# A change to a kernel

A Trainium2 kernel in raw Bass. Each change is traced through the code before it is run; then its result is given, and at the end why.

## The inputs

The reference program's inputs, by name, type and shape:

~~~text
L0_attn_x: float32 [2, 1024, 128]
L0_attn_w_down_q: float32 [64, 128]
L0_attn_w_down_kv: float32 [64, 128]
L0_attn_w_up_q: float32 [1024, 64]
L0_attn_w_up_k: float32 [1024, 64]
L0_attn_w_up_v: float32 [1024, 64]
L0_attn_w_out: float32 [128, 1024]
L0_attn_ln_scale: float32 [128]
L0_attn_ln_bias: float32 [128]
L0_ffn_gate_w: float32 [128, 8]
L0_ffn_gate_b: float32 [8]
L0_ffn_w1: float32 [8, 128, 512]
L0_ffn_b1: float32 [8, 512]
L0_ffn_w2: float32 [8, 512, 128]
L0_ffn_b2: float32 [8, 128]
L0_c: float32 [2, 128]
L0_wmod: float32 [128, 768]
~~~

## The kernel

This version passes the check below. Parts that the changes do not touch are left out, as marked.

~~~python
from contextlib import ExitStack
import numpy as np
import concourse.bass as bass
from concourse import mybir
ALU = mybir.AluOpType
ACT = mybir.ActivationFunctionType
AX = mybir.AxisListType
F32 = mybir.dt.float32
F32R = mybir.dt.float32r
I32 = mybir.dt.int32
P = 128
B, S, D = 2, 1024, 128
H, DH, LAT = 16, 64, 64
NT = B * S // P
TB = S // P
HP = H // 2
NPAIR = B * HP
HALF = 512
# ... lines 19 to 22 left out
E, F = 8, 512
NSL = TB + E - 1
GS = 3
NG = B * NSL // GS
# ... lines 27 to 33 stand in the diff
WIDE_UNITS = [(1, 0), (0, 0), (1, 1), (0, 1)]
def ge(eng, sem, value):
    if value > 0:
        eng.wait_ge(sem, value)
def build(nc, t, out):
    ctx = ExitStack()
    with ctx:
        def sb(name, shape, dt=F32):
            return ctx.enter_context(nc.sbuf_tensor(name, shape, dt))
        def pb(name, shape=(P, HALF), dt=F32):
            return ctx.enter_context(nc.psum_tensor(name, list(shape), dt))
# ... lines 45 to 51 stand in the diff
        ck = sb("ck", [P, B * S], F32R)
        c_all = sb("c_all", [P, NT, LAT])
        ident = sb("ident", [P, P])
        ones = sb("ones", [P, 64])
        wmod_sb = sb("wmod_sb", [P, 6 * D])
        wd_sb = sb("wd_sb", [P, 2, 2 * LAT])
        c_col = sb("c_col", [P, B])
        c_e = sb("c_e", [P, 3, B])
        c_rep = sb("c_rep", [P, B, P])
        mod = sb("mod", [P, B, 6, D])
        lns = sb("lns", [P, 2])
        bst = sb("bst", [P, NT, 6])
        mv = sb("mv", [P, NT, 2])
        sd = sb("sd", [P, 2, NT])
        shift = sb("shift", [P, TB])
        big = sb("big", [P, 2 * S + FOLD + 4 * P + HALF + 6 * HALF + 2 * HALF])
        at = [0]
        def part(size):
            at[0] += size
            return big[:, at[0] - size:at[0]]
        rot = part(2 * S).rearrange("p (a n) -> p a n", a=2)
        w_first = part(FOLD)
        wu = part(4 * P).rearrange("p (w a c) -> p w a c", w=2, a=2)
        tmp = part(HALF)
        acc = part(6 * HALF).rearrange("p (b h n) -> p b h n", b=3, h=2)
        rr = part(2 * HALF).rearrange("p (a n) -> p a n", a=2)
# ... lines 78 to 82 left out
        q_hi = sb("q_hi", [P, 3, S], F32R)
        q_lo = sb("q_lo", [P, 3, S], F32R)
        k_hi = sb("k_hi", [P, 3, S], F32R)
        k_lo = sb("k_lo", [P, 3, S], F32R)
        hi_of, lo_of = (q_hi, k_hi), (q_lo, k_lo)
        one_row = sb("one_row", [P, P], F32R)
        neg_row = sb("neg_row", [P, 2, S], F32R)
        probs = sb("probs", [P, 4, 2, HALF])
        mx = sb("mx", [P, 2, 2, TB])
        nm = sb("nm", [P, 2, 2, 4], F32R)
        den = sb("den", [P, HALF])
        denc = sb("denc", [P, 2, 2, 4])
        rc = sb("rc", [P, 2, 2, 4])
        rc_col = sb("rc_col", [P, 2, 8])
# ... lines 97 to 108 stand in the diff
        wo_sb = p_flat[0:64, 0:H * D].rearrange("p (h d) -> p h d", h=H)
        g_tmp, g_abs = [probs[:, 2 + n, 0, :].rearrange("p (b m d) -> p b m d", b=B, m=2) for n in range(2)]
# ... lines 111 to 131 stand in the diff
        rev = sb("rev", [P, E])
        thr = sb("thr", [P, TB])
        tix = sb("tix", [P, NSL])
        again = sb("again", [P, E * TB])
        rs = sb("rs", [P, 12, TB])
        cn = sb("cn", [P, 6, E])
# ... lines 138 to 143 stand in the diff
        ps_o = pb("ps_o")
        ps_x = pb("ps_x")
        signals = {
            "cond_exp": "exp(-c) is there (scalar)",
            "cond_wide": "silu(c) as equal columns (vector)",
            "mod_product": "a part of the modulations is in PSUM (tensor)",
            "mod_copied": "and in SBUF (scalar)",
            "mod_scales": "1 is added to the scales (vector)",
            "gates": "the gates are kept away from zero (vector)",
            "residual": "a batch's x has its gated first block input (gpsimd)",
            "g_product": "half of the folded output weights is in PSUM (tensor)",
            "g_copied": "and in SBUF (scalar)",
            "g_gated": "one batch's, times its gate (gpsimd)",
            "var_ready": "variances of a batch's tokens, before the attention (vector)",
            "dev_ready": "their roots (scalar)",
            "inv_ready": "the inverse roots of batch 1's and its shifts (vector)",
            "norm0": "batch 0's x is normalised (vector)",
            "norm1": "batch 1's x is normalised (scalar)",
            "modulated": "a step of batch 1's modulation (gpsimd)",
            "tile_norm": "a tile's second normalisation, batch 0 (vector)",
            "tile_norm_1": "the same for batch 1 (scalar)",
            "features_T": "four tiles transposed (tensor)",
            "features": "and scaled and biased in SBUF (scalar)",
            "latent_product": "a part of the latents (tensor)",
            "latent_hi": "its upper bits (scalar)",
            "latent_lo": "its lower bits (batch 0: vector, batch 1: gpsimd)",
            "latent_copied": "batch 1: the whole of it is in SBUF (scalar)",
            "value_product": "a batch's latents with tokens on partitions (tensor)",
# ... lines 172 to 174 left out
            "pool_step": "gpsimd's steps that read each other",
            "vector_step": "vector's steps that read each other",
            "weights_split": "a step of the split of a pair's up projections (gpsimd)",
# ... lines 178 to 187 left out
            "max_product": "both heads' scores of 128 queries for the maxima (tensor)",
            "max_reduced": "their rows' maxima (vector)",
            "max_row": "both heads' maxima of half the queries, negated (vector)",
            "scores": "both heads' scores of a step, less the maximum (tensor)",
            "probs": "their probabilities (scalar)",
            "sums": "values times a step's probabilities, both heads (tensor)",
            "added": "a step is in the sums of probabilities (gpsimd)",
            "den_product": "a pair's denominators; half of the last pair's (tensor)",
            "den_read": "and read (scalar)",
            "den_columns": "half of the last pair's, queries on partitions (tensor)",
            "inverses": "denominators inverted (vector)",
            "sums_copied": "latent sums of half a pair are in SBUF (scalar)",
            "divided": "and divided (vector)",
            "out_product": "half a pair's share of the output (tensor)",
            "out_added": "and added to x (vector)",
            "var2_ready": "variances of batch 0's sums, then of batch 1's by halves (vector)",
            "inv2_step": "a step of batch 0's inverse roots (gpsimd)",
            "inv2_ready": "the inverse roots, batch 0's with their shifts (gpsimd)",
            "norm2_rows": "batch 0's sums normalised (scalar)",
            "norm2_scaled": "and scaled (gpsimd)",
            "norm2": "second block input: batch 0's (gpsimd), then batch 1's by halves (vector)",
            "norm2_T": "half of it transposed (tensor)",
            "norm2_features": "and in SBUF (scalar)",
            "logit_product": "a batch's logits (tensor)",
            "logits": "biased, less their maximum (vector)",
            "logit_exp": "their exponentials (scalar)",
            "counts": "running counts of the experts' tokens (vector)",
            "counts_before": "summed over partitions (tensor)",
            "weighted": "a batch's tokens times their score (vector)",
            "slots": "first a batch's slots, then its tiles' experts (vector)",
            "slots_T": "a tile of slots transposed (tensor)",
            "slots_in": "and in SBUF (scalar, then vector)",
            "hidden_product": "a tile's hidden layer (tensor)",
# ... lines 221 to 227 stand in the diff
            sem(n) for n in ("c_in", "wmod_in", "lns_in", "down_in", "rot_in", "vo_in", "gatew_in")]
        x_in = [sem(f"x_in{b}") for b in range(B)]
        up_in = sem("up_in")
        row_placed = [sem(f"row_placed{n}") for n in range(2)]
        den_cols_in, inv_out, inv_in = sem("den_cols_in"), sem("inv_out"), sem("inv_in")
        zeros_out, scattered = sem("zeros_out"), sem("scattered")
# ... lines 234 to 242 stand in the diff
            return NSTEP * p + st + 1
        def n_add(p, st):
            half, kt = divmod(st, TB)
            return 2 * (TB - 1) * p + (TB - 1) * half + max(kt, 1)
        def wait_adds(eng, p, st):
            eng.wait_ge(s["added"], n_add(p, st))
        def n_part(p, half):
            return 2 * p + half + 1
# ... lines 251 to 254 left out
        def quarter(j):
            return slice(32 * j, 32 * j + 32)
# ... lines 257 to 266 left out
        def unit_columns(q, u):
            if q < 2:
                w, half = WIDE_UNITS[u]
                return w, slice(half * HALF, (half + 1) * HALF)
            w, quarter = UNITS[u]
            return w, slice(quarter * QUART, (quarter + 1) * QUART)
        def units_of_max(q, n):
            qt, kh = 4 * (n // TB) + n % TB // 2, n % 2
            if q < 2:
                need = [WIDE_UNITS.index((0, qt // 4)), WIDE_UNITS.index((1, kh))]
            else:
                need = [UNITS.index(x) for x in ((0, qt // 2), (1, 2 * kh), (1, 2 * kh + 1))]
            return n_unit(q, max(need))
        def max_tile(n):
# ... lines 281 to 287 stand in the diff
        V_BANK = [ps_m[:, 0, :], ps_m[:, 0, :]]
        U_BANKS = [(ps_s[:, 0, :], ps_s[:, 1, :]), (ps_s[:, 2, :], ps_s[:, 3, :]), (ps_m[:, 0, :], ps_m[:, 1, :]), (ps_o[:], ps_x[:])]
        def unit_banks(q, u):
            return U_BANKS[u] if q < 2 else (ps_x[:, 0:QUART], ps_x[:, QUART:HALF])
# ... lines 292 to 294 left out
        def max_banks(q, n):
            return ps_s[:, 2 * (n % 2):2 * (n % 2) + 2, :] if q == 0 else ps_m[:]
        @block.tensor
        def _(pe):
            pe.wait_ge(s["cond_wide"], 1)
            pe.wait_ge(wmod_in, 16)
            for b in range(B):
                for n in range(2):
                    nc.tensor.matmul(ps_s[:, 2 * b + n, 0:3 * D], c_rep[:, b, :], wmod_sb[:, n * 3 * D:(n + 1) * 3 * D],
                                     start=True, stop=True).then_inc(s["mod_product"], 1)
            def folded():
                pe.wait_ge(vo_in, 32)
                for n, bank in enumerate((ps_m[:, 1, :], ps_o[:])):
# ... lines 308 to 313 left out
            def transposed(g):
                for n in range(4):
                    pe.wait_ge(s["tile_norm_1" if g >= 2 else "tile_norm"], 4 * (g % 2) + n + 1)
                    ins = nc.tensor.transpose(T_BANK[g][:, n * P:(n + 1) * P], hn[:, 4 * g + n, :], ident[:])
# ... lines 318 to 363 left out
            def score(p, st):
# ... lines 365 to 372 left out
                if 0 < p < LAST and st in (11, 15):
                    pe.wait_ge(s["out_added"], n_part(p - 1, st == 15))
                if p == LAST and st == 13:
                    pe.wait_ge(s["out_added"], n_part(p - 1, 0))
# ... lines 377 to 418 left out
            def last_outputs(half):
                pe.wait_ge(s["sums_copied"], n_part(LAST, half))
                if half == 0:
                    pe.wait_ge(s["inverses"], n_den(LAST, 0))
                pe.wait_ge(s["out_added"], n_part(LAST, half) - 1)
# ... lines 424 to 429 left out
            def outputs(p, half, bank):
                pe.wait_ge(s["divided"], n_part(p, half))
                if p % HP == 0 and half == 0:
                    pe.wait_ge(s["g_gated"], p // HP + 1)
# ... lines 434 to 469 left out
            def h2_features(b, g):
                pe.wait_ge(s["norm2"], g + 2 if b else 1)
                bank = ps_m[:, g, :] if b else ps_x[:]
                if b == 0:
                    pe.wait_ge(*lowers(LAST))
                    ge(pe, s["norm2_features"], g)
                elif g == 0:
                    pe.wait_ge(s["inverses"], n_den(LAST, 1))
                for n in range(4):
                    ins = nc.tensor.transpose(bank[:, n * P:(n + 1) * P], h2[:, TB * b + 4 * g + n, :], ident[:])
                ins.then_inc(s["norm2_T"], 1)
            def logits(b):
                pe.wait_ge(s["norm2_features"], 2 * b + 2)
                for n in range(TB):
                    ins = nc.tensor.matmul(logit_bank[b][:, n * E:(n + 1) * E], h2T[:, n * P:(n + 1) * P], gw_sb[:],
                                           start=True, stop=True)
                ins.then_inc(s["logit_product"], 1)
# ... lines 487 to 491 left out
            for p in range(NPAIR):
                for g in range(NGRP):
# ... lines 494 to 516 left out
                    if p == LAST:
# ... lines 518 to 521 left out
                        if g == 1:
                            denominators(p - 1, ps_s[:, 2, :])
                        if g == 5:
                            outputs(p - 1, 0, ps_s[:, 3, :])
# ... lines 526 to 529 left out
                    elif p > 0:
                        if g in (0, 4, 6):
                            pe.wait_ge(s["probs"], n_step(p, 2 * g + 1))
                        if g == 0:
                            denominators(p - 1, ps_s[:, 2, :])
                        if g == 4:
                            outputs(p - 1, 0, ps_s[:, 3, :])
                        if g == 6:
                            outputs(p - 1, 1, ps_s[:, 3, :])
# ... lines 539 to 541 left out
            pv(LAST, NSTEP - 1)
            den_columns(1)
            def slots_T(i, k):
                g = i // GS
# ... lines 546 to 552 stand in the diff
                    pe.wait_ge(s["slots"], 2 * (k // (NA * GS)) + 2)
                    pe.wait_ge(weights_in, 16 * E)
                expert[k] = pe.value_load(eid[0:1, k:k + 1], min_val=0, max_val=E - 1)
                pe.wait_ge(s["slots_in"], k + 1)
                pe.wait_ge(expert_in[i], 16 * (k // (2 * GS) + 1))
                ge(pe, s["hidden"], k - 1)
                for c in range(4):
                    ins = nc.tensor.matmul(ps_s[:, i % 2, c * P:(c + 1) * P], w1_sb[i][:, c * P:(c + 1) * P], xT[i % 2],
                                           start=True, stop=True)
                ins.then_inc(s["hidden_product"], 1)
            def down_e(i, k):
                pe.wait_ge(s["hidden"], k + 1)
                ge(pe, s["y_copied"], k)
                for c in range(4):
                    ins = nc.tensor.matmul(ps_s[:, 3, 0:D], hid[i % 2][:, c * P:(c + 1) * P],
                                           w2_all[:, expert[k], c * P:(c + 1) * P], start=(c == 0), stop=(c == 3 and k >= NA * GS))
# ... lines 569 to 579 stand in the diff
                        down_e((i - 1) % (2 * GS), k0 + i - 1)
                    if i in between:
# ... lines 582 to 589 stand in the diff
            down_e(2 * GS - 1, NG * GS - 1)
        @block.scalar
        def _(act):
            act.wait_ge(c_in, 16)
            nc.scalar.activation(c_e[:, 0, :], c_col[:], ACT.Exp, scale=-1.0).then_inc(s["cond_exp"], 1)
            def root(n):
                act.wait_ge(s["var_ready"], n)
                ts = slice(0, TB) if n <= 2 else slice(TB, NT)
                nc.scalar.activation(sd[:, 1, ts], sd[:, 0, ts], ACT.Sqrt).then_inc(s["dev_ready"], 1)
            root(1)
            for n in range(4):
                act.wait_ge(s["mod_product"], n + 1)
                dst = mod[:, n // 2, 3 * (n % 2):3 * (n % 2) + 3, :].rearrange("p a d -> p (a d)")
                nc.scalar.copy(dst, ps_s[:, n, 0:3 * D]).then_inc(s["mod_copied"], 1)
            def normalised(dst, src, n):
                act.wait_ge(s["inv_ready"], n + 1)
                for k in range(TB, NT):
                    ins = nc.scalar.activation(dst[:, k, :], src[:, k, :], ACT.Identity, bias=shift[:, k - TB:k - TB + 1],
                                               scale=sd[:, 0, k:k + 1])
# ... lines 609 to 612 left out
            def folded_out():
                for n, bank in enumerate((ps_m[:, 1, :], ps_o[:])):
                    act.wait_ge(s["g_product"], n + 1)
                    nc.scalar.copy(g_raw[:, n * HALF:(n + 1) * HALF], bank).then_inc(s["g_copied"], 1)
            def features(g):
# ... lines 618 to 620 left out
                nc.scalar.activation(hT[:, g * HALF:(g + 1) * HALF], T_BANK[g], ACT.Identity,
                                     bias=lns[:, 1:2], scale=lns[:, 0:1]).then_inc(s["features"], 1)
            def latent_upper(n):
# ... lines 624 to 626 left out
                nc.scalar.copy((cq, ck)[w][:, c:c + HALF], C_BANK[n]).then_inc(s["latent_hi"], 1)
                if n >= 4:
                    nc.scalar.copy(latent_raw[n - 4], C_BANK[n][64:128, :]).then_inc(s["latent_copied"], 1)
            def values_out(b):
                act.wait_ge(s["value_product"], b + 1)
                nc.scalar.copy(c_all[:, TB * b:TB * b + TB, :].rearrange("p a l -> p (a l)"), V_BANK[b]).then_inc(s["values"], 1)
            def upper(q, u):
# ... lines 634 to 637 left out
                nc.scalar.copy(hi_of[w][:, q % 3, c], unit_banks(q, u)[0]).then_inc(s["upper"], 1)
            def expo(p, st):
                act.wait_ge(s["scores"], n_step(p, st))
                n = n_step(p, st) - 4
                if n > 0:
                    act.wait_ge(s["sums"], n)
                    if n <= NSTEP * LAST:
                        wait_adds(act, *divmod(n - 1, NSTEP))
                nc.scalar.activation(probs[:, st % 4, :, :], ps_s[:, 2 * (st % 2):2 * (st % 2) + 2, :], ACT.Exp,
                                     scale=SCALE).then_inc(s["probs"], 1)
            def o_out(p, half):
                act.wait_ge(s["sums"], NSTEP * p + TB * half + TB)
                ge(act, s["out_product"], n_part(p, half) - (2 if half else 4))
                nc.scalar.copy(ou[:, buf(p, half), :], ps_o[:]).then_inc(s["sums_copied"], 1)
            def den_out(p, bank, half=0):
# ... lines 653 to 655 left out
                nc.scalar.copy(den[:], bank).then_inc(s["den_read"], 1)
# ... lines 657 to 660 left out
            def up_copy(u):
# ... lines 662 to 664 left out
                nc.scalar.copy(turn_b[u], swapped).then_inc(s["up_copied"], 1)
            def upper_1(u):
                w, c = unit_columns(1, u)
                act.wait_ge(s["pool_rotated"], u + 1)
                nc.scalar.copy(hi_of[w][:, 1, c], turn_a[u]).then_inc(s["pool_upper"], 1)
            root(3)
            normalised(h0, x_sb, 0).then_inc(s["norm1"], 1)
# ... lines 672 to 692 left out
            def h2_rows(tiles):
                act.wait_ge(s["inv2_ready"], 1)
                for k in tiles:
                    ins = nc.scalar.activation(h2[:, k, :], x_sb[:, k, :], ACT.Identity, bias=shift[:, k:k + 1],
                                               scale=sd[:, 0, k:k + 1])
                ins.then_inc(s["norm2_rows"], 1)
            def h2T_out(b, g):
                act.wait_ge(s["norm2_T"], 2 * b + g + 1)
                nc.scalar.copy(h2T[:, g * HALF:(g + 1) * HALF], ps_m[:, g, :] if b else ps_x[:]).then_inc(s["norm2_features"], 1)
            def exp_logits(b):
                act.wait_ge(s["logits"], b + 1)
                nc.scalar.activation(rt[b][:, 1, :], rt[b][:, 0, :], ACT.Exp).then_inc(s["logit_exp"], 1)
            for p in range(NPAIR):
                for g in range(NGRP):
                    if p > 0 and g == (2 if p == LAST else 1):
                        den_out(p - 1, ps_s[:, 2, :])
# ... lines 709 to 720 left out
                    if p == HP + 2 and g in (3, 4, 5, 6):
# ... lines 722 to 728 left out
            def hidden(i, k):
                act.wait_ge(s["hidden_product"], k + 1)
                ge(act, s["y_product"], k - 1)
                for c in range(4):
                    ins = nc.scalar.activation(hid[i % 2][:, c * P:(c + 1) * P], ps_s[:, i % 2, c * P:(c + 1) * P], ACT.Relu,
                                               bias=b1_sb[i][:, c:c + 1])
                ins.then_inc(s["hidden"], 1)
            def slots_out(i, k):
                act.wait_ge(s["slots_T"], k + 1)
                ge(act, s["hidden_product"], k - 1)
# ... lines 739 to 746 stand in the diff
                    slots_out((k + 1) % (2 * GS), k + 1)
                hidden(k % (2 * GS), k)
                if k:
                    y_out((k - 1) % (2 * GS), k - 1)
                if k in T_FEAT:
                    h2T_out(1, T_FEAT.index(k))
                if k == T_LOG:
                    exp_logits(1)
            for k in range(NA * GS, NG * GS):
                hidden(k % (2 * GS), k)
                if k == NA * GS:
                    y_out((k - 1) % (2 * GS), k - 1)
        @block.gpsimd
        def _(pool):
            V = nc.gpsimd
            V.memset(ident[:], 0.0).then_inc(s["pool_step"], 1)
            pool.wait_ge(s["pool_step"], 1)
            V.affine_select(out=ident[:], in_=ident[:], compare_op=ALU.not_equal, fill=1.0, base=0,
                            pattern=[[-1, P]], channel_multiplier=1).then_inc(s["tables"], 1)
# ... lines 766 to 772 stand in the diff
                            pattern=[[1, P]], channel_multiplier=-1)
            V.iota(rev[:], [[-1, E]], base=E, channel_multiplier=0, allow_small_or_imprecise_dtypes=True)
            V.iota(thr[:], [[P, TB]], base=0, channel_multiplier=0, allow_small_or_imprecise_dtypes=True)
            V.iota(tix[:], [[1, NSL]], base=0, channel_multiplier=0,
                   allow_small_or_imprecise_dtypes=True).then_inc(s["tables"], 1)
            def split(q):
# ... lines 779 to 781 left out
                tiles = lambda a: a.rearrange("p w a c -> p (w a) c")
                hi, lo, whole = tiles(wh[:, q % 2, :, :, :]), tiles(wl[:, q % 2, :, :, :]), tiles(wu[:])
                one = ones_sq[:].unsqueeze(1).to_broadcast([P, 4, P])
                V.tensor_tensor(hi, whole, one, ALU.mult).then_inc(s["weights_split"], 1)
# ... lines 786 to 789 left out
            def wide(b, m):
                return mod[:, b, m:m + 1, :].to_broadcast([P, TB, D])
            def gated(b):
                pool.wait_ge(s["g_copied"], 2)
                pool.wait_ge(s["value_product"], b + 1)
                V.tensor_tensor(g_all[:, b, :, :], g_raw.rearrange("p (j d) -> p j d", d=D),
                                mod[:, b, 2:3, :].to_broadcast([P, HP, D]), ALU.mult).then_inc(s["g_gated"], 1)
            def residual(b, step):
                tb = slice(b * TB, (b + 1) * TB)
                if step == 0:
                    pool.wait_ge(s["tile_norm_1" if b else "tile_norm"], TB)
                    V.tensor_tensor(h0[:, tb, :], h0[:, tb, :], wide(b, 2), ALU.mult).then_inc(s["residual"], 1)
                else:
                    pool.wait_ge(s["residual"], 2 * b + 1)
                    V.tensor_tensor(x_sb[:, tb, :], x_sb[:, tb, :], h0[:, tb, :], ALU.add).then_inc(s["residual"], 1)
            def modulate(step):
                hb = h0[:, TB:NT, :]
# ... lines 807 to 811 left out
                V.tensor_tensor(hb, hb, wide(1, 1 - step), (ALU.mult, ALU.add)[step]).then_inc(s["modulated"], 1)
# ... lines 813 to 816 left out
            def latent_lower(n):
# ... lines 818 to 821 left out
                V.tensor_tensor(dst, latent_raw[n - 4], dst.bitcast(F32), ALU.subtract).then_inc(s["latent_lo"], 1)
            def turn_1(u):
# ... lines 824 to 828 left out
                V.tensor_tensor(a, a, cos_sb[:, c], ALU.mult).then_inc(s["pool_turned"], 1)
                V.tensor_tensor(b, b, sin_sb[:, c], ALU.mult).then_inc(s["pool_turned"], 1)
                pool.wait_ge(s["pool_turned"], 2 * u + 2)
                V.tensor_tensor(a, a, b, ALU.add).then_inc(s["pool_rotated"], 1)
# ... lines 833 to 845 left out
            def add(p, st):
                half, kt = divmod(st, TB)
                pool.wait_ge(s["probs"], n_step(p, st))
                if kt == 1:
                    first = probs[:, (st - 1) % 4, :, :]
                    ge(pool, s["den_product"], n_den(p + half - 2))
# ... lines 852 to 854 left out
                V.tensor_tensor(acc[:, buf(p, half), :, :], first, probs[:, st % 4, :, :], ALU.add).then_inc(s["added"], 1)
            def inverse_root_0():
# ... lines 857 to 863 left out
                V.tensor_tensor(shift[:], mv[:, 0:TB, 0], v, ALU.mult).then_inc(step, 1)
                pool.wait_ge(step, 3)
                V.tensor_tensor(shift[:], zero[:, 0:TB], shift[:], ALU.subtract).then_inc(s["inv2_ready"], 1)
            def modulate_2(step):
                hb = h2[:, 0:TB, :]
# ... lines 869 to 872 left out
                V.tensor_tensor(hb, hb, wide(0, 4 - step), (ALU.mult, ALU.add)[step]).then_inc(s[("norm2_scaled", "norm2")[step]], 1)
# ... lines 874 to 876 left out
                V.tensor_tensor(v, v, half_neg[:, 0:4], ALU.pow).then_inc(s["inv2_ready"], 1)
            def scatter(b):
                pool.wait_ge(zeros_out, 16 * B)
                pool.wait_ge(s["slots"], 2 * b + 1)
# ... lines 881 to 887 stand in the diff
                        add(p, st)
                    if st == 0 and p == HP + 2:
                        inverse_root_0()
                    if st == 0 and p in (HP + 3, HP + 4):
                        modulate_2(p - HP - 3)
# ... lines 893 to 896 left out
                        latent_lower(p + 3)
                        pool.wait_ge(s["latent_lo"], p + 4)
                    if st == 0 and p < 4:
# ... lines 900 to 917 stand in the diff
            V = nc.vector
            def then(ins):
                seq[0] += 1
                ins.then_inc(s["vector_step"], 1)
                dve.wait_ge(s["vector_step"], seq[0])
# ... lines 923 to 930 left out
            def statistics(src, tiles):
                for k in tiles:
                    ins = V.bn_stats(bst[:, k, :], src[:, k, :])
                then(ins)
                for k in tiles:
                    ins = V.bn_aggr(mv[:, k, :], bst[:, k, :])
                then(ins)
                ts = slice(tiles[0], tiles[-1] + 1)
                V.tensor_scalar_add(sd[:, 0, ts], mv[:, ts, 1], EPS).then_inc(s["var_ready"], 1)
            def inverse(tiles, n):
                ts = slice(tiles[0], tiles[-1] + 1)
                dve.wait_ge(s["dev_ready"], n)
                then(V.reciprocal(sd[:, 0, ts], sd[:, 1, ts]))
                if n >= 3:
                    V.scalar_tensor_tensor(out=shift[:], in0=mv[:, ts, 0], scalar=-1.0, in1=sd[:, 0, ts],
                                           op0=ALU.mult, op1=ALU.mult).then_inc(s["inv_ready"], 1)
            def normalise(dst, src, tiles):
                for k in tiles:
                    ins = V.tensor_scalar(dst[:, k, :], src[:, k, :], mv[:, k, 0:1], sd[:, 0, k:k + 1],
                                          ALU.subtract, ALU.mult)
                    if dst is hn:
# ... lines 952 to 965 left out
            normalise(h0, x_sb, T0).then_inc(s["norm0"], 1)
# ... lines 967 to 983 left out
            def turn(q, u):
# ... lines 985 to 988 left out
                V.tensor_tensor(straight, straight, cos_sb[:, c], ALU.mult).then_inc(s["turned"], 1)
                part = tmp[:, 0:c.stop - c.start]
                ge(dve, s["rotated"], n - 1)
                V.tensor_tensor(part, swapped, sin_sb[:, c], ALU.mult).then_inc(s["turned"], 1)
                dve.wait_ge(s["turned"], 2 * n)
                V.tensor_tensor(straight, straight, part, ALU.add).then_inc(s["rotated"], 1)
# ... lines 995 to 1013 left out
            V.tensor_scalar_add(mod[:, :, 1:5:3, :], mod[:, :, 1:5:3, :], 1.0).then_inc(s["mod_scales"], 1)
# ... lines 1015 to 1018 left out
            V.scalar_tensor_tensor(out=gates, in0=g_tmp, scalar=-1.0, in1=gates,
                                   op0=ALU.add, op1=ALU.mult).then_inc(s["gates"], 1)
# ... lines 1021 to 1040 left out
            def divide(p, half):
# ... lines 1042 to 1044 left out
                V.tensor_tensor(o, o, rr[:, half, :], ALU.mult).then_inc(s["divided"], 1)
            def out_add(p, half, bank):
                dve.wait_ge(s["out_product"], n_part(p, half))
                if p % HP == 0 and half == 0:
                    dve.wait_ge(s["residual"], 2 * (p // HP) + 2)
                k = (p // HP) * TB + 4 * half
                xt = x_sb[:, k:k + 4, :]
                V.tensor_tensor(xt, xt, bank.rearrange("p (t d) -> p t d", d=D), ALU.add).then_inc(s["out_added"], 1)
# ... lines 1053 to 1055 left out
            def out_add_last(half):
                dve.wait_ge(s["out_product"], n_part(LAST, half))
# ... lines 1058 to 1066 left out
                ins.then_inc(s["out_added"], 1)
                dve.wait_ge(s["out_added"], n_part(LAST, half))
# ... lines 1069 to 1072 left out
            def block_norm(tiles):
# ... lines 1074 to 1079 left out
                ts = slice(tiles[0], tiles[-1] + 1)
                V.tensor_scalar_add(sd[:, 0, ts], mv[:, ts, 1], EPS).then_inc(s["var2_ready"], 1)
            def block_out(half):
                tiles = T1[4 * half:4 * half + 4]
                ts = slice(tiles[0], tiles[-1] + 1)
# ... lines 1085 to 1091 left out
                V.tensor_tensor(h2[:, ts, :], h2[:, ts, :], wide(3), ALU.add).then_inc(s["norm2"], 1)
# ... lines 1093 to 1097 left out
            def judge(b):
# ... lines 1099 to 1105 left out
                V.tensor_tensor(r[0], r[2], tok(rs[:, 0, :]), ALU.subtract).then_inc(s["logits"], 1)
            def choose(b):
# ... lines 1108 to 1135 left out
                V.tensor_tensor_scan(count, again[:], one_hot, 0.0, ALU.mult, ALU.add).then_inc(s["counts"], 1)
# ... lines 1137 to 1141 left out
            def find_slots(b):
# ... lines 1143 to 1155 left out
                V.tensor_scalar_add(slot[:, b * TB:(b + 1) * TB], rs[:, 0, :], -1.0).then_inc(s["slots"], 1)
# ... lines 1157 to 1159 left out
                V.tensor_scalar(eid[:, b * NSL:(b + 1) * NSL], tcount[:], float(E - 1), None, ALU.min).then_inc(s["slots"], 1)
                dve.wait_ge(s["slots"], 2 * b + 2)
            for p in range(NPAIR):
                for g in range(NGRP):
# ... lines 1164 to 1185 left out
                    if p == HP + 1:
# ... lines 1187 to 1198 left out
            out_add(p - 1, 0, ps_s[:, 3, :])
# ... lines 1200 to 1211 left out
            find_slots(1)
            def slots_out(i, k):
                dve.wait_ge(s["slots_T"], k + 1)
                dve.wait_ge(s["hidden_product"], k - 1)
# ... lines 1216 to 1223 stand in the diff
                    if i < 2 * GS - 1:
                        slots_out(i + 1, k0 + i + 1)
                    if i > i0 or not first:
                        y_out((i - 1) % (2 * GS), k0 + i - 1)
            tiles(4 * GS, True, GS)
# ... lines 1229 to 1240 stand in the diff
                ge(sp, s["weights_split"], 2 * q)
                sp.dma_start(wu[:], t["wqk"][q % HP]).then_inc(up_in, 16)
            def max_rows(q, half):
                sp.wait_ge(s["max_row"], 2 * q + half + 1)
                if q >= 2:
                    sp.wait_ge(s["scores"], n_step(q - 2, TB * half + TB - 1))
                for h in range(2):
                    for n in range(4):
                        row = neg_row[64 * h:64 * h + 1, q % 2, half * HALF + n * P:half * HALF + (n + 1) * P]
                        sp.dma_start(row.bitcast(F32), nm[:, half, h, n:n + 1].bitcast(F32)).then_inc(row_placed[half], 16)
            def den_cols(p, halves):
                sp.wait_ge(s["den_read"], n_den(p))
                ge(sp, s["inverses"], p)
# ... lines 1254 to 1257 left out
            def inv_rows(p, halves):
                sp.wait_ge(s["inverses"], p + 1)
                some = slice(halves[0], halves[-1] + 1)
                sp.dma_start(rd_dram[some].rearrange("a h (p f) -> p (a h) f", f=4),
                             rc[:, some, :, :].rearrange("p a h f -> p (a h) f")).then_inc(inv_out, 16)
            def inv_spread(p, halves):
                sp.wait_ge(inv_out, 16 * (p + 1))
                for half in halves:
# ... lines 1266 to 1271 stand in the diff
            def tokens(g):
                sp.dma_start(x_sb[:, 4 * g:4 * g + 4, :],
                             t["x"][4 * g * P:4 * (g + 1) * P, :].rearrange("(t p) d -> p t d", p=P)).then_inc(x_in[g // 2], 16)
            sp.dma_start(c_col[:], t["c_t"]).then_inc(c_in, 16)
            tokens(0)
            tokens(1)
# ... lines 1278 to 1281 left out
            tokens(2)
            tokens(3)
# ... lines 1284 to 1286 left out
            sp.dma_start(wo_sb, t["wo"]).then_inc(vo_in, 16)
            weights(1)
            sp.dma_start(gw_sb[:], t["gate_w"]).then_inc(gatew_in, 16)
            sp.dma_start(gb_sb[:], t["gate_b"].to_broadcast([P, E])).then_inc(gatew_in, 16)
# ... lines 1291 to 1297 stand in the diff
            max_rows(0, 1)
            weights(3)
            for p in range(NPAIR):
                if p > 0:
                    max_rows(p, 1)
                    if p == LAST:
                        sp.wait_ge(s["rotated"], all_units(LAST))
                        sp.wait_ge(s["weights_split"], 2 * NPAIR)
                        sp.wait_ge(s["g_gated"], B)
                        expert_weights(0, E)
                    den_cols(p - 1, (0, 1))
                    inv_rows(p - 1, (0, 1))
                    inv_spread(p - 1, (0, 1))
                if p < LAST:
# ... lines 1312 to 1352 stand in the diff
    cos = np.concatenate([np.cos(freqs), np.cos(freqs)], -1)[:, ::2].T
    sin = np.concatenate([np.sin(freqs), np.sin(freqs)], -1)[:, ::2].T
    return (np.ascontiguousarray(np.concatenate([cos] * 4), dtype=np.float32),
            np.ascontiguousarray(np.concatenate([-sin, sin] * 2), dtype=np.float32))
def layout(i):
    def up(w):
        w = np.asarray(w).reshape(HP, 2, DH // 2, 2, LAT).transpose(0, 4, 1, 3, 2)
        w = np.stack([w, w[:, :, :, ::-1]], 2).reshape(HP, LAT, 2, P)
# ... lines 1361 to 1363 left out
    return {
        "x": f(i["L0_attn_x"]).reshape(B * S, D),
# ... lines 1366 to 1373 left out
        "wo": f(np.asarray(i["L0_attn_w_out"]).T.reshape(H, DH, D).transpose(1, 0, 2)),
        "gate_w": f(i["L0_ffn_gate_w"]), "gate_b": f(i["L0_ffn_gate_b"]).reshape(1, E),
        "expert_w2": f(np.asarray(i["L0_ffn_w2"]).reshape(E, 4, P, D).transpose(0, 2, 1, 3).reshape(E, P, 4 * D)),
        "experts": f(np.concatenate([np.asarray(i["L0_ffn_w1"]),
                                     np.asarray(i["L0_ffn_b1"]).reshape(E, 4, P).transpose(0, 2, 1),
                                     np.broadcast_to(np.asarray(i["L0_ffn_b2"])[:, None, :], (E, P, D))], 2)),
# ... lines 1380 to 1391 left out
~~~

## The check

Each version is built for the chip and then run in the instruction-level simulator with its race detector on. The run must end, and the outputs must be finite and agree with the reference within bounds. A version can fail by a data race, a semaphore race, a deadlock, NaN or inf, wrong values, a read of memory that it has not written, or a refusal by the build. The simulator fills memory that was never written with NaN and refuses most reads of bytes that still belong to an earlier tile.

## Change 1, to the kernel above

~~~diff
--- before.py
+++ after.py
@@ -27,7 +27,7 @@
 NA = NG // B
 FOLD = H // 2 * D + F // P + D
 WROW = F + F // P + D
-PARTS = [(0, 4), (4, 8), (8, 12), (12, 15), (15, 16)]
+ROW = D + 4
 EPS = 1e-5
 SCALE = 0.125
 UNITS = [(1, 0), (1, 1), (0, 0), (1, 2), (1, 3), (0, 1), (0, 2), (0, 3)]
@@ -45,7 +45,8 @@
         def sem(name):
             return ctx.enter_context(nc.semaphore(name))
         x_sb = sb("x_sb", [P, NT, D])
-        h0 = sb("h0", [P, NT, D])
+        h0_row = sb("h0", [P, NT, ROW])
+        h0 = h0_row[:, :, 0:D]
         hn = sb("hn", [P, NT, D])
         hT = sb("hT", [P, B * S])
         cq = sb("cq", [P, B * S], F32R)
@@ -97,12 +98,12 @@
         head_row = sb("head_row", [P, 2])
         ou = sb("ou", [P, 3, HALF])
         h2T = sb("h2T", [P, S])
-        moe = sb("moe", [P, 4 * GS + 2, D])
+        xs_row = sb("xs_row", [P, 2, GS, ROW])
+        moe = sb("moe", [P, 2 * GS + 2, D])
         hid_sb = sb("hid_sb", [P, 2, HALF])
         rt_sb = sb("rt_sb", [P, 12, TB * E])
         rd_dram = nc.dram_tensor("rd_dram", [2, 2, HALF], F32, kind="Internal").ap()
-        xs_dram = [nc.dram_tensor(f"xs_dram{b}", [NSL * P, D], F32, kind="Internal").ap() for b in range(B)]
-        ys_dram = [nc.dram_tensor(f"ys_dram{b}", [NSL * P, D], F32, kind="Internal").ap() for b in range(B)]
+        xs_dram = [nc.dram_tensor(f"xs_dram{b}", [NSL * P, ROW], F32, kind="Internal").ap() for b in range(B)]
         flat = lambda a: a.rearrange("p a n -> p (a n)")
         p_flat = probs[:].rearrange("p s h n -> p (s h n)")
         wuv_sb = w_first[0:64, 0:H * LAT].rearrange("p (h l) -> p h l", h=H)
@@ -111,21 +112,21 @@
         g_raw = w_first[:, 0:HP * D]
         turn_a = [hid_sb[:, n, :] for n in range(2)] + [rr[:, 0, :], acc[:, 2, 0, :]]
         turn_b = [h2T[:, n * HALF:(n + 1) * HALF] for n in range(2)] + [rr[:, 1, :], acc[:, 2, 1, :]]
-        latent_raw = [moe[:].rearrange("p a d -> p (a d)")[64:128, n * HALF:(n + 1) * HALF] for n in range(3)]
+        latent_raw = [moe[:].rearrange("p a d -> p (a d)")[64:128, n * HALF:(n + 1) * HALF] for n in range(2)]
+        latent_raw.append(xs_row[:].rearrange("p g t d -> p (g t d)")[64:128, 0:HALF])
         latent_raw.append(rt_sb[:].rearrange("p a d -> p (a d)")[64:128, 0:HALF])
         g_all = hT[:].rearrange("p (b j d) -> p b j d", b=B, d=D)
-        h2, xw, yg = hn, h0, hn
+        h2, xw = hn, h0
         w1_sb = [ring[:, i, 0:F] for i in range(2 * GS)]
         b1_sb = [ring[:, i, F:F + F // P] for i in range(2 * GS)]
         b2_sb = [ring[:, i, F + F // P:WROW] for i in range(2 * GS)]
-        xs = moe[:, 0:2 * GS, :].rearrange("p (g t) d -> p g t d", g=2)
-        ys = moe[:, 2 * GS:4 * GS, :].rearrange("p (g t) d -> p g t d", g=2)
-        xT = [moe[:, 4 * GS + n, :] for n in range(2)]
+        ys = moe[:, 0:2 * GS, :]
+        xT = [moe[:, 2 * GS + n, :] for n in range(2)]
         hid = [hid_sb[:, n, :] for n in range(2)]
         rt = [rt_sb[:], wmod_sb[:].rearrange("p (a n) -> p a n", a=12)]
         gw_sb = sb("gw_sb", [P, E])
         gb_sb = sb("gb_sb", [P, E])
-        zero = sb("zero", [P, D])
+        zero = sb("zero", [P, ROW])
         tri = sb("tri", [P, P])
         ones_sq = sb("ones_sq", [P, P])
         half_neg = sb("half_neg", [P, TB])
@@ -138,6 +139,7 @@
         cmp3 = sb("cmp3", [P, E, NSL])
         tcount = sb("tcount", [P, NSL])
         slot = sb("slot", [P, NT], I32)
+        token = sb("token", [P, B * NSL], I32)
         eid = sb("eid", [P, B * NSL], I32)
         ps_s = pb("ps_s", (P, 4, HALF))
         ps_m = pb("ps_m", (P, 2, HALF))
@@ -221,7 +223,8 @@
             "hidden": "with bias and relu (scalar)",
             "y_product": "a tile's outputs (tensor)",
             "y_copied": "and in SBUF (scalar, then vector with b2)",
-            "done": "a part of the result (vector)",
+            "y_scaled": "times the gate (gpsimd, then vector)",
+            "token_ids": "the tokens of a group's slots (gpsimd)",
         }
         s = {n: sem("s_" + n) for n in signals}
         c_in, wmod_in, lns_in, down_in, rot_in, vo_in, gatew_in = [
@@ -234,9 +237,8 @@
         group_in = [sem(f"group_in{n}") for n in range(2)]
         weights_in = sem("weights_in")
         expert_in = [sem(f"expert_in{n}") for n in range(2 * GS)]
-        group_out = [sem(f"group_out{n}") for n in range(2)]
-        gathered = [sem(f"gathered{g}") for g in range(len(PARTS))]
-        result_out = sem("result_out")
+        placed = [sem(f"placed{n}") for n in range(2 * GS)]
+        base_out = [sem(f"base_out{b}") for b in range(B)]
         block = ctx.enter_context(nc.Block())
         LAST = NPAIR - 1
         def n_step(p, st):
@@ -281,7 +283,7 @@
             return 4 * (n // TB) + n % TB // 2, n % 2
         def rows(h):
             return slice(64 * h, 64 * h + 64)
-        T_FEAT, T_LOG, T_CN = (0, 2), 3, 7
+        T_FEAT, T_LOG, T_CN, T_SCAT = (0, 2), 3, 6, 7
         T_BANK = [ps_s[:, 0, :], ps_s[:, 1, :], ps_m[:, 0, :], ps_m[:, 1, :]]
         C_BANK = [ps_s[:, 2, :], ps_s[:, 3, :], ps_s[:, 0, :], ps_s[:, 1, :],
                   ps_m[:, 0, :], ps_m[:, 1, :], ps_o[:], ps_x[:]]
@@ -546,7 +548,7 @@
                 if i % GS == 0:
                     pe.wait_ge(group_in[g % 2], 16 * (k // (2 * GS) + 1))
                 ge(pe, s["slots_in"], k)
-                nc.tensor.transpose(ps_s[:, 2, 0:P], xs[:, g % 2, i % GS, :], ident[:]).then_inc(s["slots_T"], 1)
+                nc.tensor.transpose(ps_s[:, 2, 0:P], xs_row[:, g % 2, i % GS, 0:D], ident[:]).then_inc(s["slots_T"], 1)
             expert = {}
             def up_e(i, k):
                 if k % (NA * GS) == 0:
@@ -569,11 +571,13 @@
                 if k < NA * GS:
                     ins = nc.tensor.matmul(ps_s[:, 3, 0:D], ones_sq[0:1, :], b2_sb[i][0:1, :], start=False, stop=True)
                 ins.then_inc(s["y_product"], 1)
-            def tiles(k0, lead=True, follow=True, between={}):
+            def tiles(k0, lead=True, follow=True, inside={}, between={}):
                 if lead:
                     slots_T(0, k0)
                 for i in range(2 * GS):
                     up_e(i, k0 + i)
+                    if i in inside:
+                        inside[i]()
                     if i < 2 * GS - 1 or follow:
                         slots_T((i + 1) % (2 * GS), k0 + i + 1)
                     if i or k0:
@@ -582,8 +586,8 @@
                         between[i]()
             slots_T(0, 0)
             last_outputs(1)
-            tiles(0, lead=False, between={T_FEAT[0]: lambda: h2_features(1, 0), T_FEAT[1]: lambda: h2_features(1, 1),
-                                          T_LOG: lambda: logits(1)})
+            tiles(0, lead=False, inside={T_LOG: lambda: logits(1)},
+                  between={T_FEAT[0]: lambda: h2_features(1, 0), T_FEAT[1]: lambda: h2_features(1, 1)})
             tiles(2 * GS, lead=False, between={T_CN - 2 * GS: lambda: counts_before(1)})
             for g2 in range(2, NG // 2):
                 tiles(g2 * (2 * GS), lead=g2 > 2, follow=False)
@@ -739,8 +743,8 @@
                 nc.scalar.copy(xT[i % 2], ps_s[:, 2, 0:P]).then_inc(s["slots_in"], 1)
             def y_out(i, k):
                 act.wait_ge(s["y_product"], k + 1)
-                ge(act, group_out[i // GS], 16 * (k // (2 * GS)))
-                nc.scalar.copy(ys[:, i // GS, i % GS, :], ps_s[:, 3, 0:D]).then_inc(s["y_copied"], 1)
+                ge(act, placed[i], 16 * (k // (2 * GS)))
+                nc.scalar.copy(ys[:, i, :], ps_s[:, 3, 0:D]).then_inc(s["y_copied"], 1)
             slots_out(0, 0)
             for k in range(NA * GS):
                 if k + 1 < NA * GS:
@@ -766,7 +770,9 @@
             V.memset(ones_sq[:], 1.0)
             V.memset(half_neg[:], -0.5)
             V.memset(again[:], 1.0).then_inc(s["pool_step"], 1)
-            V.memset(zero[:], 0.0).then_inc(s["pool_step"], 1)
+            V.memset(zero[:, 0:D], 0.0)
+            V.memset(zero[:, D:ROW].bitcast(I32), 1 << 20).then_inc(s["pool_step"], 1)
+            V.iota(h0_row[:, :, D:D + 1].bitcast(I32), [[P, NT], [0, 1]], base=0, channel_multiplier=1)
             pool.wait_ge(s["pool_step"], 3)
             V.memset(again[:].rearrange("p (e t) -> p e t", e=E)[:, :, 0:1], 0.0)
             V.affine_select(out=tri[:], in_=ones_sq[:], compare_op=ALU.is_gt, fill=0.0, base=0,
@@ -881,7 +887,7 @@
                 pool.wait_ge(s["weighted"], b + 1)
                 for k in range(b * TB, (b + 1) * TB):
                     nc.gpsimd.indirect_dma_start(out=xs_dram[b], out_offset=bass.IndirectOffsetOnAxis(ap=slot[:, k:k + 1], axis=0),
-                                                 in_=xw[:, k, :], in_offset=None).then_inc(scattered, 16)
+                                                 in_=h0_row[:, k, :], in_offset=None).then_inc(scattered, 16)
             for p in range(LAST):
                 for st in range(NSTEP):
                     if st % TB:
@@ -900,18 +906,37 @@
                         residual(p // 2, p % 2)
                     if st == 0 and p == 4:
                         gated(1)
+            def token_ids(g):
+                pool.wait_ge(group_in[g % 2], 16 * (g // 2 + 1))
+                V.tensor_copy(token[:, GS * g:GS * g + GS],
+                              xs_row[:, g % 2, :, D].bitcast(I32)).then_inc(s["token_ids"], 1)
+            def place(k):
+                i = k % (2 * GS)
+                pool.wait_ge(s["token_ids"], k // GS + 1)
+                pool.wait_ge(s["y_scaled"], k + 1)
+                nc.gpsimd.indirect_dma_start(out=out, out_offset=bass.IndirectOffsetOnAxis(ap=token[:, k:k + 1], axis=0),
+                                             in_=ys[:, i, :], in_offset=None, bounds_check=NT * P - 1, oob_is_err=False,
+                                             compute_op=ALU.add).then_inc(placed[i], 16)
+            def scale(k):
+                pool.wait_ge(s["y_copied"], k + 1)
+                y = ys[:, k % (2 * GS), :]
+                V.tensor_tensor(y, y, mod[:, 0, 5, :], ALU.mult).then_inc(s["y_scaled"], 1)
             scatter(0)
             inverse_root(0)
+            token_ids(0)
+            token_ids(1)
             inverse_root(1)
-            scatter(1)
-            for b in range(B):
-                groups = NG // B * (b + 1)
-                for n in range(2):
-                    pool.wait_ge(group_out[n], 16 * ((groups + 1 - n) // 2))
-                for k in range(b * TB, (b + 1) * TB):
-                    nc.gpsimd.indirect_dma_start(out=yg[:, k, :], out_offset=None, in_=ys_dram[b],
-                                                 in_offset=bass.IndirectOffsetOnAxis(ap=slot[:, k:k + 1], axis=0)
-                                                 ).then_inc(gathered[[k < n1 for _, n1 in PARTS].index(True)], 16)
+            pool.wait_ge(base_out[0], 16)
+            for k in range(NG * GS):
+                if k == T_SCAT:
+                    scatter(1)
+                if k == NA * GS:
+                    pool.wait_ge(base_out[1], 16)
+                if k < NA * GS:
+                    scale(k)
+                place(k)
+                if k % GS == 1 and k // GS + 2 < NG:
+                    token_ids(k // GS + 2)
         @block.vector
         def _(dve):
             seq = [0]
@@ -1216,8 +1241,10 @@
                 V.tensor_copy(xT[i % 2], ps_s[:, 2, 0:P]).then_inc(s["slots_in"], 1)
             def y_out(i, k):
                 dve.wait_ge(s["y_product"], k + 1)
-                ge(dve, group_out[i // GS], 16 * (k // (2 * GS)))
-                V.tensor_tensor(ys[:, i // GS, i % GS, :], ps_s[:, 3, 0:D], b2_sb[i], ALU.add).then_inc(s["y_copied"], 1)
+                ge(dve, placed[i], 16 * (k // (2 * GS)))
+                V.tensor_tensor(ys[:, i, :], ps_s[:, 3, 0:D], b2_sb[i], ALU.add).then_inc(s["y_copied"], 1)
+                dve.wait_ge(s["y_copied"], k + 1)
+                V.tensor_tensor(ys[:, i, :], ys[:, i, :], mod[:, 1, 5, :], ALU.mult).then_inc(s["y_scaled"], 1)
             def tiles(k0, first, i0=0):
                 slots_out(i0, k0 + i0)
                 for i in range(i0, 2 * GS):
@@ -1229,12 +1256,6 @@
             for g2 in range(3, NG // 2):
                 tiles(g2 * (2 * GS), False)
             y_out(2 * GS - 1, NG * GS - 1)
-            for g, (n0, n1) in enumerate(PARTS):
-                ts = slice(n0, n1)
-                dve.wait_ge(gathered[g], 16 * (n1 - n0))
-                then(V.tensor_tensor(yg[:, ts, :], yg[:, ts, :],
-                                     mod[:, n0 // TB, 5:6, :].to_broadcast([P, n1 - n0, D]), ALU.mult))
-                V.tensor_tensor(x_sb[:, ts, :], x_sb[:, ts, :], yg[:, ts, :], ALU.add).then_inc(s["done"], 1)
         @block.sync
         def _(sp):
             def weights(q):
@@ -1266,6 +1287,10 @@
                     for h in range(2):
                         sp.dma_start(rr[64 * h:64 * h + 64, half, :],
                                      rd_dram[half, h:h + 1, :].to_broadcast([64, HALF])).then_inc(inv_in, 16)
+            def base(b):
+                sp.wait_ge(s["out_added"], n_part(HP * (b + 1) - 1, 1))
+                sp.dma_start(out[b * S:(b + 1) * S, :].rearrange("(t p) d -> p t d", p=P),
+                             x_sb[:, b * TB:(b + 1) * TB, :]).then_inc(base_out[b], 16)
             def expert_weights(e0, e1):
                 for e in range(e0, e1):
                     sp.dma_start(w2_all[:, e, :], t["expert_w2"][e]).then_inc(weights_in, 16)
@@ -1291,7 +1316,7 @@
             sp.wait_ge(s["tables"], 2)
             for b in range(B):
                 sp.dma_start(xs_dram[b].rearrange("(t p) d -> p t d", p=P),
-                             zero[:].unsqueeze(1).to_broadcast([P, NSL, D])).then_inc(zeros_out, 16)
+                             zero[:].unsqueeze(1).to_broadcast([P, NSL, ROW])).then_inc(zeros_out, 16)
             weights(2)
             sp.wait_ge(s["constants"], 1)
             max_rows(0, 0)
@@ -1312,41 +1337,37 @@
                     max_rows(p + 1, 0)
                 if p + 4 <= LAST:
                     weights(p + 4)
+                if p == HP + 1:
+                    base(0)
             def expert_data(g, par, i):
                 k = g * GS + i
                 ge(sp, s["y_copied"], k - 2 * GS + 1)
                 e = sp.value_load(eid[0:1, k:k + 1], min_val=0, max_val=E - 1)
                 sp.dma_start(ring[:, par * GS + i, :], t["experts"][e]).then_inc(expert_in[par * GS + i], 16)
-            def slot_rows(dram, g):
-                b = g // NA
-                return dram[b][(g - b * NA) * (GS * P):(g - b * NA + 1) * (GS * P), :].rearrange("(t p) d -> p t d", p=P)
             def slots_in(g, par):
+                b, n = divmod(g, NA)
                 ge(sp, s["slots_T"], GS * (g - 1))
-                sp.wait_ge(scattered, 16 * TB * (g // NA + 1))
-                sp.dma_start(xs[:, par, :, :], slot_rows(xs_dram, g)).then_inc(group_in[par], 16)
-            def store(g, par):
-                sp.wait_ge(s["y_copied"], GS * (g + 1))
-                sp.dma_start(slot_rows(ys_dram, g), ys[:, par, :, :]).then_inc(group_out[par], 16)
+                ge(sp, s["token_ids"], g - 1)
+                sp.wait_ge(scattered, 16 * TB * (b + 1))
+                rows = xs_dram[b][n * (GS * P):(n + 1) * (GS * P), :].rearrange("(t p) d -> p t d", p=P)
+                sp.dma_start(xs_row[:, par, :, :], rows).then_inc(group_in[par], 16)
             def group(g, par):
                 expert_data(g, par, 0)
                 slots_in(g, par)
                 expert_data(g, par, 1)
                 expert_data(g, par, 2)
-                if g >= 2:
-                    store(g - 2, par)
+                if g == 1:
+                    base(1)
             sp.wait_ge(s["divided"], n_part(LAST - 1, 1))
             sp.wait_ge(s["slots"], 2)
             for g in range(NG):
                 if g == NA:
                     sp.wait_ge(s["slots"], 4)
                 group(g, g % 2)
-            store(NG - 2, 0)
-            store(NG - 1, 1)
-            for g, (n0, n1) in enumerate(PARTS):
-                sp.wait_ge(s["done"], g + 1)
-                sp.dma_start(out[n0 * P:n1 * P, :].rearrange("(t p) d -> p t d", p=P),
-                             x_sb[:, n0:n1, :]).then_inc(result_out, 16)
-            sp.wait_ge(result_out, 16 * len(PARTS))
+            for n in range(2 * GS):
+                sp.wait_ge(placed[n], 16 * (NG // 2))
+            for b in range(B):
+                sp.wait_ge(base_out[b], 16)
 def tables():
     inv_freq = 1.0 / 10000.0 ** (np.arange(0, DH, 2, dtype=np.float32) / DH)
     freqs = np.outer(np.arange(S, dtype=np.float32), inv_freq)
~~~

### Trace

1. Hunks in order.
 - `PARTS` goes; `ROW = D + 4` = 132.
 - `h0` becomes columns 0:128 of `h0_row` [128,16,132].
 - `xs_row` [128,2,3,132] replaces the `xs` part of `moe`, which shrinks from 14 to 8 blocks. `xs_dram` rows are 132 wide and `ys_dram` goes.
 - `latent_raw[2]` moves into `xs_row`; `ys`, `xT` and `zero` change; `token` is new.
 - Semaphores: `done`, `group_out`, `gathered`, `result_out` go; `y_scaled`, `token_ids`, `placed` (6), `base_out` (2) come.
 - Tensor: `logits(1)` moves to `inside`; `T_CN` goes from 7 to 6.
 - Scalar: `y_out` waits on `placed[i]`.
 - Gpsimd: iota of token ids, scatter of whole rows, `token_ids`, `scale`, `place`.
 - Vector: `y_out` scales; the final sum goes.
 - Sync: `base`, changed `slots_in`, new ending.

2. Space and aliases. Per partition: `h0` +256 B, `xs_row` +3168, `moe` -3072, `zero` +16, `token` +120, about +0.5 KiB. The growth is small and the total cannot be formed. `latent_raw` 0 and 1 need 1024 columns of `moe`, exactly 8*128. `latent_raw[2]` needs 512 of 792. `slots_in` overwrites it after `scattered`, which pool issues after its `latent_lower` and `pool.wait_ge(s["latent_lo"], p + 4)`. Closed.

3. Token ids. The iota gives `128*k + p`, the row of `out`. Padding rows carry `1 << 20`, above `bounds_check=NT * P - 1` = 2047, so they are skipped. The copy to `token` is int32 below 2^24, exact even through fp32. The iota has no increment of its own, but the later `tix` iota raises `tables`; the scatter waits on `weighted`, from vector, which needs tables such as `thr`. The vector wait itself is left out.

4. Are all 132 columns of the scattered row written? The iota writes `h0_row[:, :, D:D + 1]` only, column 128. `h0_row` is a new name and `h0` covers 0:128, so nothing writes columns 129 to 131, yet `in_=h0_row[:, k, :]` moves them. They go on to `xs_dram` and `xs_row`. Compute reads `xs_row[..., 0:D]` and column `D` alone, so the NaN filling reaches no arithmetic and no output. Only a check on the DMA's own source would object; this stays open as a risk.

5. Moved `logits(1)`. At i=3 it follows `up_e(3)` and waits `norm2_features` 4. Scalar does `h2T_out(1,1)` at k=2, after `y_out(1)`; tensor issued `down_e(1)` and `h2_features(1,1)` at i=2. Scalar's `slots_out(4)` needs the later `slots_T(4)`, which does not block k=2. No cycle.

6. Start of the tail. `token_ids(1)` precedes `inverse_root(1)` and needs `group_in[1]` 16. Sync's `slots_in(1)` has thresholds 0 for `slots_T` and `token_ids`, and comes before `base(1)`, so it does not need the last attention sums. `base(0)` waits `out_added` 16, `base(1)` waits 32, both reached by vector.

7. Middle trips. `slots_in(2)` needs `slots_T` 3, `token_ids` 1 and, before it, `y_copied` 1. Pool's `token_ids(2)` at k=1 then gets `group_in[0]` 32. At k=7 `scatter(1)` needs vector's batch 1 slots; tensor's `counts_before(1)` comes after `down_e(5)`, which waits `y_copied` 5, and scalar's first six `y_out` have threshold 0 on `placed`. At k=10 `token_ids(5)` needs `group_in[1]` 48: sync wants `token_ids` 4 (pool k=7), `slots_T` 12, `y_copied` 10, the last needing `placed[3]` 16 from `place(3)`. At k=13 `token_ids(6)` wants `y_copied` 13, that is `placed[0]` 32, from `place(6)`. Deadlock is not found.

8. The end. Each `placed[i]` gets 5 DMAs, 80, and sync waits `16 * (NG // 2)` = 80. `y_out(k)` waits for the previous place from its own slot, so at most one DMA per `placed` semaphore is in flight when the next is issued. This follows the Trainium skill's DMA page, one semaphore per in-flight slot.

9. `out` is written by `base(1)` while `place(0..14)` may run. The actual rows are disjoint: batch 0 tokens are below 1024 and `base(1)` writes 1024 and up. From k=15 pool waits `base_out[1]`. Tokens appear once, so accumulates do not meet on a row. Whether the detector takes the whole of `out` as the target of an indirect DMA is not shown.

10. `y_scaled` has two producers. Pool's `scale(k)` raises it for k = 0..14; vector's `y_out(k)` for k = 15..29. `place(14)` waits `y_scaled` 15, meant to be the completion of `scale(14)`. Can vector's first increment come before that? Vector's `y_out(15)` waits:
 - `y_product` 16, from `down_e(15)`, which waits `y_copied` 15, from scalar's `y_out(14)`, which waits `placed[2]` 32, that is `place(8)`;
 - `placed[3]` ≥ 16*(15//6) = 32, that is `place(9)`.
 Nothing there names `scale(10)` to `scale(14)`.

11. Is an order hidden in the inputs of tile 15? `slots_T(15)` needs `group_in[1]` 48; `slots_in(5)` needs `token_ids` 4, from pool k=7, and `scattered` 256, also k=7. `expert_data` for 15 and 16 needs `y_copied` 10 and 11, raised by scalar. Vector's preceding `slots_out(17)` needs `slots_T` 18 and `hidden_product` 16; tile 17 wants `y_copied` 12 for its weights. All are scalar or tensor events. `scale(14)` waits only `y_copied` 15, the same event that releases `down_e(15)`, so the two run side by side.

12. Consequence. With fourteen pool increments done and `scale(14)` still running, vector's increment makes 15 and `place(14)` may read `ys[2]` half scaled. The engine's own order does not repair this: the Trainium skill's GPSIMD page says that completion gates what waits on the semaphore and does not hold back the next Pool instruction. `y_copied` also changes engines at 15, but there vector's increment follows `y_product` 16, which follows `y_copied` 15, so it is ordered; `y_scaled` lacks such a link.

13. Weighing. Deadlock, space, indices and counts close. The unwritten pad columns are moved on every schedule but never computed with, so they fail only if a DMA source is checked. The handover of `y_scaled` from gpsimd to vector is unordered on the printed lines: the wait for 15 can be met by either engine's increment. The forecast is a semaphore race on `y_scaled` around tiles 14 and 15.

Verdict before the run: it fails with a semaphore race (chance of passing: 24 in 100).

### Result

The version read memory that it had not written, or went out of bounds.

~~~text
RuntimeError: Attempt to read data for sbuf tensor h0 (id: 7) accessed memory that's partially uninitialized
~~~

## Trying a fix

Step 4 found this fault. The message's `h0` is the tensor behind `h0_row`; columns 129 to 131 of its 132 are the unwritten part that `in_=h0_row[:, k, :]` reads. The iota has to fill `D:ROW`, as the memset of `zero` already does.

~~~diff
--- before.py
+++ after.py
@@ -773,5 +773,5 @@
             V.memset(zero[:, 0:D], 0.0)
             V.memset(zero[:, D:ROW].bitcast(I32), 1 << 20).then_inc(s["pool_step"], 1)
-            V.iota(h0_row[:, :, D:D + 1].bitcast(I32), [[P, NT], [0, 1]], base=0, channel_multiplier=1)
+            V.iota(h0_row[:, :, D:ROW].bitcast(I32), [[P, NT], [0, ROW - D]], base=0, channel_multiplier=1)
             pool.wait_ge(s["pool_step"], 3)
             V.memset(again[:].rearrange("p (e t) -> p e t", e=E)[:, :, 0:1], 0.0)
~~~

The iota now writes four equal ids per token, so every scattered row is initialised; column `D`, space and semaphore counts stay as they were. The stopped run may have hidden steps 10 to 12: vector's `y_scaled` increment for tile 15 is not ordered after `scale(14)` or after the wait in `place(14)`. That possible semaphore race weighs heavily, with a smaller doubt about `base(1)` beside the indirect writes to `out`. Chance of passing: 42 in 100.

The patched version failed with a semaphore race.

~~~text
SemaphoreRace: DVE (I-12172) increments semaphore 177:s_y_scaled from 15 to 16 and is not ordered after Pool (I-9671)'s wait for it >= 11, which can be met by Pool (I-9667) (incremented it to 11) and also by this update: on hardware the wait may pass after either.
~~~

### A second try, on top of the first

The first fault is gone and the one that steps 10 to 12 foresaw now shows. `place(10)`, Pool I-9671, waits for `y_scaled` >= 11; `scale(10)`, I-9667, raises it to 11. DVE I-12172, the multiplication in vector's `y_out(15)`, raises it to 16. Its `placed[3]` wait for 32 covers `place(9)`, hence only `scale(0)` to `scale(9)`; the chain through `y_product` adds none later. So its increment follows neither the wait for 11 nor that count's last increment. The change's two-engine `y_scaled` set this off. Vector must see all fifteen pool increments before its first. A wait for k before that multiplication supplies 15 at tile 15; a wait in pool could not hold vector back. `y_copied` also changes engines, but through `y_product` it is already ordered.

~~~diff
--- before.py
+++ after.py
@@ -1245,4 +1245,5 @@
                 V.tensor_tensor(ys[:, i, :], ps_s[:, 3, 0:D], b2_sb[i], ALU.add).then_inc(s["y_copied"], 1)
                 dve.wait_ge(s["y_copied"], k + 1)
+                dve.wait_ge(s["y_scaled"], k)
                 V.tensor_tensor(ys[:, i, :], ys[:, i, :], mod[:, 1, 5, :], ALU.mult).then_inc(s["y_scaled"], 1)
             def tiles(k0, first, i0=0):
~~~

Tile 15's multiplication now follows `scale(0)` to `scale(14)`, so its increment is ordered after every increment that pool's waits count. Later waits count vector's own earlier multiplications. No deadlock appears: `scale(14)` needs scalar's `y_copied` 15, and `token_ids(6)`, ahead of it in pool, needs `group_in[0]` 64, which rests on tiles up to 14. The remaining risk is `base(1)` beside indirect accumulates into `out`, if the detector takes the whole tensor as their target. Chance of passing: 72 in 100.

The patched version passed the check.

The run confirms both patches together: initialised rows and ordered `y_scaled` increments; it was not run on a chip. The first hunk was run alone and ended the uninitialised read; the second was not run without the first. The doubt about `base(1)` did not materialise. "Vector must see all fifteen" holds only while both engines share `y_scaled`. With separate semaphores the tile 15 multiplication would need no such wait, so the patch orders it after pool's last scalings although they work on other slots of `ys`.

## Why change 1 failed

A read of memory that was never written can make a version fail; the check states this, and the first failing run shows that it covers a DMA source. Before the change `h0` was `D` wide, and the scatter moved `xw[:, k, :]`, with no padding.

The second rule concerns a wait for at least a count. An increment that the wait does not count is safe when it is ordered after the wait, or after the increments that the wait counted. Otherwise, with equal increments as here, either one may meet the wait. Before the change vector alone applied the gate, after `gathered`, and `y_scaled` did not exist.

On a chip the three words would be arbitrary bytes. They travel to `xs_dram` and `xs_row`, but compute reads only `xs_row[..., 0:D]` and column `D`, so by the code only the checker objects here.

The trace in hindsight. Step 4 left the first fault open, assuming without support that a DMA source might escape the check. The check lists "a read of memory that it has not written" without exempting DMAs, and `scatter(0)` stands in pool's program before every `scale` and `place`. Step 13 therefore ranked a fault certain on every schedule below a later one, and the verdict named the wrong first failure.

Steps 10 to 12 were right about the second fault: the first try's run reported it. That report falls at `place(10)`, the start of the range in step 10, where step 12 pictured `place(14)`.

Steps 7 and 11 place `token_ids` 4 at pool k=7, but the fourth increment is `token_ids(3)`, at k=4. Their conclusions stand, since `scattered` 256 does come from k=7. Step 11's "All are scalar or tensor events" does not fit `token_ids` and `scattered`, which come from pool, but both stand in pool's program before `scale(10)`.

To carry over. When a change pads a row and moves it whole by DMA, check that every column of the padding has been written before the DMA reads it, even if no later instruction computes with it. When two engines raise one semaphore in turn, check for each wait that every increment it does not count is ordered after the wait or after the increments that it counts, or give each engine its own semaphore.
